# A change to a kernel

A Trainium2 kernel in raw Bass. Each change is traced through the code before it is run; then its result is given, and at the end why.

## The inputs

From the reference program:

~~~python
kernel_name = 'mk_sandwich_d1_jaxref_r4_061a62'
~~~

The reference program's inputs, by name, type and shape:

~~~text
L0_attn_hidden_states: float32 [2, 1024, 512]
L0_attn_w_qkv: float32 [512, 1536]
L0_attn_b_qkv: float32 [1536]
L0_attn_w_proj: float32 [512, 512]
L0_attn_b_proj: float32 [512]
L0_ffn_gate_w: float32 [8, 512]
L0_ffn_w1: float32 [8, 352, 512]
L0_ffn_w2: float32 [8, 512, 352]
L0_ffn_w3: float32 [8, 352, 512]
L0_ffn_sw1: float32 [352, 512]
L0_ffn_sw2: float32 [512, 352]
L0_ffn_sw3: float32 [352, 512]
L0_ffn_expert_bias: float32 [8]
~~~

## The kernel

This version passes the check below. Parts that the changes do not touch are left out, as marked.

~~~python
import math
from contextlib import ExitStack
import numpy as np
import concourse.bass as bass
from concourse import mybir
F32 = mybir.dt.float32
F32R = mybir.dt.float32r
BF16 = mybir.dt.bfloat16
U32 = mybir.dt.uint32
I32 = mybir.dt.int32
ALU = mybir.AluOpType
ACT = mybir.ActivationFunctionType
AXIS = mybir.AxisListType
P = 128
B, S, D = 2, 1024, 512
HEADS, HD = 16, 32
# ... lines 17 to 21 left out
CHUNKS = B * HALVES
TT = CH // P
QT = S // P
HID = 352
MT = 3
MROWS = [128, 128, HID - 256]
E = 8
EPS = 1e-5
MASKED = -1e30
QMID = 256
def slopes():
    start = 2.0 ** (-2.0 ** (-(math.log2(HEADS) - 3)))
    return np.array([start * start ** i for i in range(HEADS)], np.float32)
# ... lines 35 to 41 stand in the diff
    rel = np.where(c <= p, HD * (c - p), MASKED).astype(np.float32)
    pos_key = (P * (np.arange(8)[None, :] - 4) + p - QMID).astype(np.float32)
    pos_query = (-HD * (P * (np.arange(QT)[None, :] % 4) + p - QMID)).astype(np.float32)
    k, q = np.arange(P)[:, None], np.arange(P)[None, :]
    return {
        "rel": rel,
        "pos": np.concatenate([pos_key, pos_query], 1),
        "slopes": np.broadcast_to(slopes().reshape(GROUPS, 1, 4), (GROUPS, P, 4)).copy(),
        "ident": np.eye(P, dtype=np.float32),
        "future": np.where(k > q, np.float32(MASKED), np.float32(0)),
        "lists": np.broadcast_to(listed(), (P, LISTED)).copy(),
        "upper": np.where(k < q, np.float32(1), np.float32(0)),
    }
class Chain:
# ... lines 56 to 66 left out
    def count(self):
        return self.base + self.n
    def link(self, eng, ins):
        self.post(ins)
        eng.wait_ge(self.sem, self.count)
# ... lines 72 to 92 left out
    return 2 * (u % 2)
def score_bank(v, e):
    return 3 + (2 * v + e) % 3
MAX_AT = spread_maxima()
PROJ_AT = [6, 7, 9, 10]
ROOTS_AT = [17, 22]
MAX_BY = 1 + max(v for v in range(NS) if MAX_AT[v])
def group_of(v):
    pair, qc, _ = SCORE_UNITS[v]
    return 2 * pair + qc
GROUP_LAST = [max(v for v in range(NS) if group_of(v) == g) for g in range(4)]
GROUP_END = {v: g for g, v in enumerate(GROUP_LAST)}
TS = 256
# ... lines 106 to 127 stand in the diff
RING = 4
G_PARTS = ((slice(0, P), slice(0, MT - 1)), (slice(0, MROWS[-1]), slice(MT - 1, MT)))
def slot(u):
    return SEATED.index(u) % SEATS
def bank(u):
    return 2 * slot(u)
def used(u):
    return SEATED.index(u) + 1
def freed(u):
    return SEATED.index(u) // SEATS + 1
def root_of(c, n):
    return ROOTS.index((c, n)) + 1
def tail_bank(c, t):
# ... lines 141 to 143 left out
def build(nc, x_in, wqkv, bqk, bv, wp, bp, gate, fold, w1, w3, w2, sw1, sw3, sw2, eb,
          rel, pos, slp_in, ident_in, future_in, lists_in, upper_in, out):
    ctx = ExitStack()
    with ctx:
        def sem(name):
            return ctx.enter_context(nc.semaphore(name))
        def place(stack, name, shape, dt):
            return stack.enter_context(nc.sbuf_tensor(name, shape, dt))
# ... lines 152 to 156 left out
        ro_d = nc.dram_tensor("results_by_tile", (TILES * TS, D), BF16, kind="Internal").ap()
# ... lines 158 to 208 left out
        with ExitStack() as a:
            bp_c = place(a, "bp_c", [P, D], F32)
            x_c = place(a, "x_c", [P, TT, D], F32)
            y_c = [place(a, "y_c0", [P, TT, D], F32)]
# ... lines 213 to 223 left out
            lists = place(a, "lists", [P, LISTED], F32)
# ... lines 225 to 231 left out
            masked = place(a, "masked", [P, 2, TT, E], F32)
            weight = place(a, "weight", [P, CHUNKS, 2, TT], F32)
            rank_c = place(a, "rank_c", [P, CHUNKS, 1, TT, E], F32)
            row_c = place(a, "row_c", [P, 1, TT, E], F32)
            posf = place(a, "posf", [P, 2, TT], F32)
            counts = place(a, "counts", [P, E + 1], F32)
            step = place(a, "step", [P, 1, E], F32)
            more = place(a, "more", [P, 8, 8], F32)
            heldby = place(a, "heldby", [P, 1, E], F32)
            upto = place(a, "upto", [P, 8, 8], F32)
            ends = place(a, "ends", [P, 1, E], F32)
            firsts = place(a, "firsts", [P, 1, 1, E], F32)
            last_from = place(a, "last_from", [P, 1, 1, E], F32)
# ... lines 245 to 255 stand in the diff
            y_c += [place(a, f"y_c{n}", [P, TT, D], F32) for n in range(1, 3)]
            xT = place(a, "xT", [P, DC, CH], F32)
            xT_hi = place(a, "xT_hi", [P, DC, CH], F32R)
            xT_lo = place(a, "xT_lo", [P, DC, CH], F32R)
            g_c = place(a, "g_c", [P, MT, CH], F32)
# ... lines 261 to 267 stand in the diff
            with ExitStack() as raws:
                s13_raw = [place(raws, f"s13_raw{k}", [P, DC, HID], F32) for k in range(2)]
            g_hi = place(a, "g_hi", [P, MT, CH], F32R)
            g_lo = place(a, "g_lo", [P, MT, CH], F32R)
            ring += [place(a, f"ring{n}", [P, D], BF16) for n in range(1, RING)]
        with ExitStack() as a:
# ... lines 274 to 280 stand in the diff
                ro = place(t, "ro", [P, 2, 2, D], BF16)
# ... lines 282 to 288 stand in the diff
        gin_hi.append(g_hi)
        gin_lo.append(g_lo)
        iota_e = lists[:, 0:8].rearrange("p (a b e) -> p a b e", a=1, b=1)
# ... lines 292 to 297 stand in the diff
        ident_loaded = sem("ident_loaded")
        biases_in = sem("biases_in")
        mask_in = sem("mask_in")
        upper_in_place = sem("upper_in_place")
        ones_set = sem("ones_set")
        pads_in = sem("pads_in")
        waited_alone = sem("waited_alone")
        consts_b = sem("consts_b")
        routed_in = sem("routed_in")
        wraw_in = [sem(f"wraw_in{n}") for n in range(3)]
        w_hi_done = sem("w_hi_done")
        w_lo_done = sem("w_lo_done")
        ax_in = sem("ax_in")
# ... lines 311 to 352 left out
        c_x = sem("c_x")
# ... lines 354 to 356 left out
        c_chain = sem("c_chain")
        c_var = sem("c_var")
        c_std = sem("c_std")
        c_y1 = sem("c_y1")
        c_x1 = sem("c_x1")
# ... lines 362 to 373 left out
        tab_done = sem("tab_done")
        rows_done = sem("rows_done")
# ... lines 376 to 402 left out
        def wait_alone(eng, sem, value):
            eng.wait_ge(sem, value)
            eng.sem_inc(waited_alone, 1)
        @block.sync
        def _(sp):
# ... lines 408 to 428 left out
            sp.dma_start(pos_b[:, :], pos).then_inc(b_tab, 16)
# ... lines 430 to 438 left out
            def load_pair(it, par, pair):
# ... lines 440 to 443 left out
                heads = slice(2 * pair, 2 * pair + 2)
                for t, dst, halves in ((0, q_st[par], (0, 1, 0)), (1, k_st[par], (0, 0, 1))):
                    for r, l in enumerate(halves):
                        sp.dma_start(dst[HD * r:HD * (r + 1), heads, :].bitcast(F32),
# ... lines 448 to 537 left out
            sp.dma_start(x_c[:, :, :], x_chunks[0]).then_inc(c_x, 16)
# ... lines 539 to 555 left out
            sp.dma_start(gate_c[:, :, :], gate).then_inc(c_w, 16)
            sp.dma_start(fold_c[:, :], fold).then_inc(c_w, 16)
            sp.dma_start(eb_c[:, 0, :], eb).then_inc(c_w, 16)
            sp.dma_start(lists[:, :], lists_in).then_inc(c_w, 16)
            store_recips(STEPS - 1)
            def residual_out(n):
                sp.wait_ge(c_x1, n + 1)
                sp.dma_start(x1_d[n], x_c[:, :, :]).then_inc(x1_stored, 16)
            def residual_in(n):
                sp.wait_ge(c_xn, n)
                sp.wait_ge(x1_stored, 16 * n)
                sp.dma_start(x_c[:, :, :], x_chunks[n]).then_inc(c_x, 16)
# ... lines 568 to 590 left out
            sp.wait_ge(tab_done, 1)
# ... lines 592 to 594 left out
            def tile_in(s):
                row = sp.value_load(tab_r[0:1, s:s + 1], min_val=0, max_val=ROWS - TS)
                if s >= 3:
                    sp.wait_ge(e_first, MT * (s - 2))
                sp.dma_start_transpose(xsT[:, s % 3, :, :], xs_d[bass.ds(row, TS), :]
                                       ).then_inc(xs_in[s % 3], 16)
            def load_g(c):
                for k, g in ((0, gin_hi[c]), (1, gin_lo[c])):
                    for rows, tiles in G_PARTS:
                        sp.dma_start(g[rows, tiles, :].bitcast(F32), g_d[c, k, rows, tiles, :]
                                     ).then_inc(g_in[c], 16)
            def load_x1(c):
                sp.dma_start(x1_t[c % 2][:, :, :], x1_d[c]).then_inc(f_x1[c % 2], 16)
            def store_y(c, h):
                sp.wait_ge(f_out[h], c + 1)
                sp.dma_start(out_chunks[c, :, 2 * h:2 * h + 2, :],
                             y_t[c % 2][:, 2 * h:2 * h + 2, :]).then_inc(y_stored[c % 2], 16)
# ... lines 612 to 623 stand in the diff
                    sp.wait_ge(g_out, 16 * 4 * (CHUNKS - 1))
                    sp.dma_start(s2_raw[:, :, :], sw2.rearrange("m p n -> p m n")).then_inc(s2_in, 16)
                if s in (4, 6, 8):
                    load_g(s // 2 - 2)
                if s in (10, 12):
                    load_x1(s // 2 - 5)
            for c in range(CHUNKS):
                for h in range(2):
                    store_y(c, h)
                if c + 2 < CHUNKS:
                    load_x1(c + 2)
            for n in range(2):
                sp.wait_ge(y_stored[n], 16 * 2 * CHUNKS // 2)
        @block.gpsimd
        def _(pool):
# ... lines 639 to 651 left out
            for e in range(E + 1):
                pool.dma_start(xs_d[REGION * e:REGION * e + TS, :].rearrange("(h p) n -> p h n", p=P),
                               empty[:, :, :].to_broadcast([P, TS // P, D])).then_inc(pads_in, 16)
            pool.wait_ge(b_tab, 32)
            pool.wait_ge(a_xn, CHUNKS)
            def alibi_table(it, par, h):
                if not (isinstance(it, int) and it == 0 and h < 2):
                    wait_alone(pool, b_max, (it * 4 + h - 1) * QT)
                pool.tensor_scalar(alibi[h % 2][:, :], rel_b[:, :], slp[par][:, h:h + 1], None,
                                   ALU.mult).then_inc(b_alibi, 1)
            def tables(it, par, n):
# ... lines 663 to 667 left out
                for h in range(4):
                    last = pool.tensor_scalar(key_bias[par][:, h, :], pos_b[:, 0:8],
                                              slp[par][:, h:h + 1], None, ALU.mult)
# ... lines 671 to 688 left out
            def normalise_heads(c):
                for g in range(GROUPS):
                    if g == 0:
                        wait_alone(pool, c_att, 16 * (c + 1))
                    if g % 2 == 0:
                        wait_alone(pool, c_rec, 16 * 4 * (2 * c + g // 2 + 1))
                    pool.tensor_tensor(att_c[:, g, :], att_c[:, g, :], rec_c[:, g % 2, :], ALU.mult
                                       ).then_inc(c_mul, 1)
            normalise_heads(0)
            for k in range(2):
                pool.wait_ge(c_sraw[k], 16)
                pool.tensor_copy(s13_hi[:, k, :, :], s13_raw[k][:, :, :]).then_inc(c_shi, 1)
            normalise_heads(1)
            pool.wait_ge(b_pv, STEPS * NS)
# ... lines 703 to 715 stand in the diff
                        wait_alone(pool, c_place, c + 1)
                    for t in range(TT):
                        n = 2 * TT * c + TT * k + t
                        wait_alone(pool, c_xs, n + 1)
                        pool.indirect_dma_start(
                            out=xs_d[:, :],
                            out_offset=bass.IndirectOffsetOnAxis(place_c[:, c, k, t:t + 1], 0),
                            in_=ring[n % RING][:, :], in_offset=None).then_inc(xs_out[n % RING], 16)
                elif u[0] == "hid":
                    _, c, m = u
                    r = MROWS[m]
                    wait_alone(pool, c_ghi, c * MT + m + 1)
                    if c:
# ... lines 729 to 732 left out
            pool.wait_ge(ro_out[0], 16 * ((TILES + 1) // 2))
            pool.wait_ge(ro_out[1], 16 * (TILES // 2))
# ... lines 735 to 745 left out
        def _(act):
# ... lines 747 to 801 left out
            def root(n):
# ... lines 803 to 811 left out
            def act_step(it, par, maxima=True):
                for v in range(NS):
                    for n, at in enumerate(ROOTS_AT):
                        if not maxima and v == at:
                            root(n + 1)
# ... lines 817 to 831 left out
            def act_hidden(c, m):
                u = ("hid", c, m)
# ... lines 834 to 836 left out
                if t >= 2:
                    prev = ("hid", (t - 2) // MT, (t - 2) % MT)
# ... lines 839 to 844 left out
            def act_rows(c, k):
                act.wait_ge(c_weight, c + 1)
                act.wait_ge(c_xn, c + 1)
                for t in range(TT):
# ... lines 849 to 851 left out
                    act.activation(ring[n % RING][:, :], y_c[c % 3][:, t, :], ACT.Copy,
                                   scale=weight[:, c, k, t:t + 1]).then_inc(c_xs, 1)
            def act_experts():
                act.wait_ge(c_silu, MT * CHUNKS)
                for s in range(TILES):
# ... lines 857 to 868 left out
                expert_out(TILES - 1)
# ... lines 870 to 875 left out
            for u in PLAN:
                if u[0] == "tr":
                    _, c, h = u
                    if c and h == 0:
                        act.wait_ge(c_use, used(("gate", c - 1)))
# ... lines 881 to 885 left out
                elif u[0] == "hilo":
                    c = u[1]
                    for h in range(2):
                        v = ("tr", c, h)
                        act.wait_ge(c_free[slot(v)], freed(v))
                    if c:
                        act.wait_ge(c_use, used(("hid", c - 1, MT - 1)))
                    for d in range(DC):
                        act.copy(xT_hi[:, d, :], xT[:, d, :]).then_inc(c_xhi, 1)
                elif u[0] == "gate":
                    act.wait_ge(c_use, used(u))
                    act.copy(logT_c[:, :], ps[:, bank(u), :]).then_inc(c_free[slot(u)], 1)
                elif u[0] == "logits":
# ... lines 899 to 904 left out
                elif u[0] == "root":
                    root(root_of(*u[1:]))
                elif u[0] == "hid":
                    act_hidden(*u[1:])
                elif u[0] == "xs":
                    act_rows(*u[1:])
                elif u[0] == "experts":
# ... lines 912 to 922 left out
        def _(dve):
            ca = Chain(a_chain, A_CHAIN)
            cc = Chain(c_chain, None)
            def norm_a(c):
# ... lines 927 to 931 left out
                wait_alone(dve, a_chain, ca.count)
                for t in range(TT):
                    last = dve.bn_aggr(mv_a[:, t, :], st_a[:, t, :])
                ca.link(dve, last)
                dve.tensor_scalar(var_a[:, :], mv_a[:, :, 1], EPS, None, ALU.add).then_inc(a_var, 1)
                dve.wait_ge(a_std, c + 1)
                ca.link(dve, dve.reciprocal(rstd_a[:, :], std_a[:, :]))
                for t in range(TT):
                    last = dve.tensor_scalar(xn_a[:, t, :], x_a[:, t, :], mv_a[:, t, 0:1],
                                             rstd_a[:, t:t + 1], ALU.subtract, ALU.mult)
# ... lines 942 to 952 left out
            def row_max(it, u):
# ... lines 954 to 961 left out
                dve.tensor_tensor_reduce(
                    scores, scores,
                    alibi[h % 2][:, S - width:S], 1.0, -3e38, ALU.add, ALU.max,
                    rowmax[:, h, i:i + 1]).then_inc(b_max, 1)
            def shifts(it, par):
# ... lines 967 to 969 left out
                for h in range(4):
                    last = dve.scalar_tensor_tensor(
                        out=shift[:, h, :], in0=pos_b[:, 8:16], scalar=slp[par][:, h:h + 1],
                        in1=rowmax[:, h, :], op0=ALU.mult, op1=ALU.subtract)
# ... lines 974 to 978 left out
            def product_out(c, g):
                slot = g % 4
                if g < 8:
                    dve.wait_ge(a_hi, c * 8 + g + 1)
                    dve.scalar_tensor_tensor(
                        out=qk_out[:, slot, 1, :], in0=ps[:, 4 + slot, :],
                        scalar=bqk_a[:, g:g + 1], in1=qk_out[:, slot, 0, :],
                        op0=ALU.add, op1=ALU.subtract).then_inc(a_ev, 1)
                else:
                    dve.wait_ge(a_mm, c * 12 + g + 1)
                    dve.tensor_tensor(v_out[:, slot, :], ps[:, 4 + slot, :], bv_a[:, :],
                                      ALU.add).then_inc(a_ev, 1)
# ... lines 991 to 1039 left out
            def gathered():
                wait_alone(dve, c_chain, cc.count)
                for t in range(TT):
                    last = dve.bn_aggr(mv_c[:, t, :], st_c[:, t, :])
                cc.link(dve, last)
                dve.tensor_scalar(var_c[:, :], mv_c[:, :, 1], EPS, None, ALU.add).then_inc(c_var, 1)
            def inverted(n):
                dve.wait_ge(c_std, n)
                cc.link(dve, dve.reciprocal(rstd_c[:, :], std_c[:, :]))
            def normed(t, dst, src):
                return dve.tensor_scalar(dst, src, mv_c[:, t, 0:1], rstd_c[:, t:t + 1],
                                         ALU.subtract, ALU.mult)
            def proj_out(u):
                _, c, h = u
                y = y_c[c % 3]
# ... lines 1055 to 1057 left out
                for t in range(2 * h, 2 * h + 2):
                    last = dve.tensor_tensor(y[:, t, :], ps[:, bank(u) + t % 2, :], bp_c[:, :], ALU.add)
                last.then_inc(c_free[slot(u)], 1)
                wait_alone(dve, c_free[slot(u)], freed(u))
                for t in range(2 * h, 2 * h + 2):
                    last = dve.bn_stats(st_c[:, t, :], y[:, t, :])
                cc.post(last)
            def norm(c, n):
                y = y_c[c % 3]
                if n in (0, 4):
                    gathered()
                elif n == 1:
                    inverted(root_of(c, 0))
                    for t in range(TT):
# ... lines 1072 to 1079 stand in the diff
                elif n == 3:
                    wait_alone(dve, c_x1, c + 1)
                    for t in range(TT):
                        last = dve.bn_stats(st_c[:, t, :], x_c[:, t, :])
                    cc.post(last)
                else:
                    inverted(root_of(c, 1))
                    for t in range(TT):
                        last = normed(t, y[:, t, :], x_c[:, t, :])
                    last.then_inc(c_xn, 1)
            invert_sums(STEPS - 2)
            dve.wait_ge(c_wp, 32)
            for t in range(TT):
                dve.wait_ge(p_proj, t + 1)
                dve.tensor_tensor(y_c[0][:, t, :], ps[:, t % 3, :], bp_c[:, :], ALU.add
                                  ).then_inc(p_out, 1)
                wait_alone(dve, p_out, t + 1)
                last = dve.bn_stats(st_c[:, t, :], y_c[0][:, t, :])
            cc.post(last)
            for n in range(6):
                norm(0, n)
# ... lines 1101 to 1103 left out
            def route(c):
                v = ("logits", c)
# ... lines 1106 to 1108 left out
                cc.link(dve, dve.tensor_tensor(scb_c[:, :, :], sc_c[:, 0, :, :],
                                               eb_c[:, :, :].to_broadcast([P, TT, E]), ALU.add))
                for t in range(TT):
                    last = dve.max(top_c[:, t, :], scb_c[:, t, :])
                cc.post(last)
                wait_alone(dve, c_chain, cc.count)
                for t in range(TT):
                    last = dve.max_index(idx_c[:, t, :], top_c[:, t, :], scb_c[:, t, :])
                cc.link(dve, last)
                cc.link(dve, dve.tensor_copy(idxf_c[:, :, :, 0], idx_c[:, :, :]))
                cc.link(dve, dve.tensor_tensor(
                    hot[:, c, :, :, :], iota_e.to_broadcast([P, 2, TT, E]),
                    idxf_c[:, :, 0:2, :].rearrange("p t k o -> p k t o").to_broadcast([P, 2, TT, E]),
                    ALU.is_equal))
                dve.tensor_tensor(both[:, TT * c:TT * (c + 1), :], hot[:, c, 0, :, :], hot[:, c, 1, :, :],
                                  ALU.add).then_inc(c_both, 1)
                cc.link(dve, dve.tensor_tensor(masked[:, :, :, :], hot[:, c, :, :, :],
                                               sc_c[:, :, :, :].to_broadcast([P, 2, TT, E]), ALU.mult))
                dve.tensor_reduce(weight[:, c, :, :], masked[:, :, :, :], AXIS.X, ALU.add
                                  ).then_inc(c_weight, 1)
            def positions(c):
                u = ("rank", c)
                dve.wait_ge(c_use, used(u))
                dve.wait_ge(c_weight, c + 1)
                dve.tensor_tensor(rank_c[:, c, 0, :, :],
                                  ps[:, bank(u), 0:TT * E].rearrange("p (t e) -> p t e", e=E),
                                  region_e[:, 0, :, :].to_broadcast([P, TT, E]), ALU.add
                                  ).then_inc(c_free[slot(u)], 1)
                dve.wait_ge(c_free[slot(u)], freed(u))
                cc.link(dve, dve.tensor_tensor(masked[:, :, :, :], hot[:, c, :, :, :],
                                               rank_c[:, c, :, :, :].to_broadcast([P, 2, TT, E]), ALU.mult))
                cc.link(dve, dve.tensor_reduce(posf[:, :, :], masked[:, :, :, :], AXIS.X, ALU.add))
                dve.tensor_copy(place_c[:, c, :, :], posf[:, :, :]).then_inc(c_place, 1)
            def table():
                u = ("count",)
                dve.wait_ge(c_use, used(u))
                dve.memset(counts[:, E:E + 1], 0.0)
                dve.tensor_copy(counts[:, 0:E], ps[:, bank(u), 0:E]).then_inc(c_free[slot(u)], 1)
                dve.wait_ge(c_free[slot(u)], freed(u))
                dve.tensor_tensor(step[:, 0, :], counts[:, 1:E + 1], counts[:, 0:E], ALU.subtract)
                cc.link(dve, dve.tensor_tensor(
                    more[:, :, :], counts[:, 0:E].rearrange("p (e o) -> p e o", o=1)
                    .to_broadcast([P, 8, 8]), sizes_j, ALU.is_gt))
                cc.link(dve, dve.tensor_reduce(heldby[:, 0, :], more[:, :, :], AXIS.X, ALU.add))
                cc.link(dve, dve.tensor_tensor(upto[:, :, :], heldby[:, :, :].to_broadcast([P, 8, 8]),
                                               lower_e, ALU.mult))
# ... lines 1155 to 1177 stand in the diff
                dve.scalar_tensor_tensor(out=firsts[:, 0, 0, :], in0=firsts[:, 0, 0, :],
                                         scalar=float(TS), in1=region_e[:, 0, 0, :], op0=ALU.mult,
                                         op1=ALU.subtract)
                cc.link(dve, dve.scalar_tensor_tensor(
                    out=moved[:, 0, 0, :], in0=heldby[:, 0, :], scalar=float(TS), in1=counts[:, 0:E],
                    op0=ALU.mult, op1=ALU.subtract))
                cc.link(dve, dve.scalar_tensor_tensor(
                    out=last_from[:, 0, 0, :], in0=heldby[:, 0, :], scalar=float(TS),
                    in1=region_e[:, 0, 0, :], op0=ALU.mult, op1=ALU.add))
                cc.link(dve, dve.tensor_scalar(last_from[:, 0, 0, :], last_from[:, 0, 0, :], float(TS),
                                               None, ALU.subtract))
            def result_rows(c):
                wide = [P, TT, E]
                cc.link(dve, dve.tensor_tensor(row_c[:, 0, :, :], rank_c[:, c, 0, :, :],
                                               last_from[:, 0, :, :].to_broadcast(wide), ALU.is_ge))
                cc.link(dve, dve.tensor_tensor(row_c[:, 0, :, :], row_c[:, 0, :, :],
                                               moved[:, 0, :, :].to_broadcast(wide), ALU.mult))
                cc.link(dve, dve.tensor_tensor(row_c[:, 0, :, :], row_c[:, 0, :, :],
                                               rank_c[:, c, 0, :, :], ALU.add))
                cc.link(dve, dve.tensor_tensor(row_c[:, 0, :, :], row_c[:, 0, :, :],
                                               firsts[:, 0, :, :].to_broadcast(wide), ALU.add))
                cc.link(dve, dve.tensor_tensor(masked[:, :, :, :], hot[:, c, :, :, :],
                                               row_c[:, :, :, :].to_broadcast([P, 2, TT, E]), ALU.mult))
                cc.link(dve, dve.tensor_reduce(posf[:, :, :], masked[:, :, :, :], AXIS.X, ALU.add))
                dve.tensor_copy(result_c[:, c, :, :], posf[:, :, :]).then_inc(rows_done, 1)
                dve.wait_ge(rows_done, c + 1)
            def dve_hidden(c, m):
                u = ("hid", c, m)
# ... lines 1206 to 1211 left out
                dve.tensor_tensor(g_c[0:r, m, :], silu[0:r, t % 2, :], ps[0:r, bank(u) + 1, :],
                                  ALU.mult).then_inc(c_free[slot(u)], 1)
            def dve_experts():
                for s in range(TILES):
                    if s >= 2:
                        dve.wait_ge(e_down, 2 * (s - 1))
                    for m in range(MT):
                        n, r = MT * s + m, MROWS[m]
                        dve.wait_ge(e_silu, n + 1)
                        dve.tensor_tensor(gr[0:r, s % 2, m, :], sil[0:r, n % 4, :],
                                          ps[0:r, 4 + n % 4, TS:2 * TS], ALU.mult).then_inc(e_gr, 1)
# ... lines 1223 to 1232 left out
                expert_out(TILES - 1)
# ... lines 1234 to 1238 left out
            def final(c):
                y, x1 = y_t[c % 2], x1_t[c % 2]
# ... lines 1241 to 1247 left out
                cc.link(dve, last)
                dve.tensor_scalar(var_c[:, :], mv_c[:, :, 1], EPS, None, ALU.add).then_inc(f_chain, 1)
# ... lines 1250 to 1252 left out
                dve.scalar_tensor_tensor(out=nmr_c[:, :], in0=mv_c[:, :, 0], scalar=-1.0,
                                         in1=rstd_c[:, :], op0=ALU.mult, op1=ALU.mult
# ... lines 1255 to 1261 left out
                wait_alone(dve, f_norm, c + 1)
                for h in range(2):
                    if h:
                        dve.wait_ge(f_act, 2 * (c + 1))
                    for t in range(2 * h, 2 * h + 2):
                        last = dve.tensor_tensor(y[:, t, :], y[:, t, :], x1[:, t, :], ALU.add)
                    last.then_inc(f_out[h], 1)
            invert_sums(STEPS - 1)
            for n in range(2):
                dve.wait_ge(att_stored[n], 16 * STEPS)
            dve.wait_ge(sums_moved, 16 * 5 * STEPS)
            for u in PLAN:
                if u[0] == "proj":
# ... lines 1275 to 1280 stand in the diff
                        dve.tensor_tensor(xT_lo[:, d, :], xT[:, d, :], xT_hi[:, d, :], ALU.subtract
                                          ).then_inc(c_xlo, 1)
                elif u[0] == "route":
                    route(u[1])
                elif u[0] == "pos":
                    positions(u[1])
                elif u[0] == "table":
                    table()
                elif u[0] == "hid":
                    dve_hidden(*u[1:])
                elif u[0] == "experts":
                    dve_experts()
            for c in range(CHUNKS):
                final(c)
        @block.tensor
        def _(pe):
# ... lines 1297 to 1440 left out
            def shared_down(c):
                if c == 0:
                    pe.wait_ge(s2_done, 1)
                    pe.wait_ge(e_act, TILES)
                    pe.wait_ge(e_dve, TILES)
                if c >= 2:
                    pe.wait_ge(f_norm, c - 1)
                    pe.wait_ge(f_act, 2 * (c - 1))
                if c < CHUNKS - 1:
                    pe.wait_ge(g_in[c], 16 * 4)
                else:
                    pe.wait_ge(c_glo, MT * CHUNKS)
                for t in range(TT):
                    tok = slice(t * P, (t + 1) * P)
                    for m in range(MT):
                        r = MROWS[m]
                        hi, lo = gin_hi[c][0:r, m, tok], gin_lo[c][0:r, m, tok]
                        split_product(ps[:, tail_bank(c, t), :],
                                      [(hi, s2_hi[0:r, m, :]), (hi, s2_lo[0:r, m, :]),
                                       (lo, s2_hi[0:r, m, :])], start=m == 0, stop=False)
            def add_routed(c):
                pe.wait_ge(f_rows[c % 2], 16 * 2 * TT * (c // 2 + 1))
                for t in range(TT):
                    for k in range(2):
# ... lines 1465 to 1472 stand in the diff
                    n = 2 * s + h
                    if s >= 2:
                        pe.wait_ge((e_act, e_dve)[h], s - 1)
                    for m in range(MT):
                        r = MROWS[m]
                        last = pe.matmul(ps[:, n % 4, :], gr[0:r, s % 2, m, h * P:(h + 1) * P],
                                         w2r[0:r, bass.ds(e, 1), m, :].rearrange("p o n -> p (o n)"),
                                         start=m == 0, stop=m == MT - 1)
                    last.then_inc(e_down, 1)
            def experts():
                pe.wait_ge(tab_done, 1)
# ... lines 1484 to 1491 stand in the diff
                        if n >= 4:
                            pe.wait_ge(e_gr, n - 3)
                        for k in range(2):
                            for d in range(DC):
                                last = pe.matmul(
                                    ps[0:r, 4 + n % 4, k * TS:(k + 1) * TS],
                                    w13r[:, bass.ds(e, 1), k, d, m * P:m * P + r]
# ... lines 1499 to 1509 stand in the diff
            for u in PLAN:
                if u[0] == "experts":
                    experts()
                if u not in SEATED:
                    continue
                if SEATED.index(u) >= SEATS:
                    pe.wait_ge(c_free[slot(u)], freed(u) - 1)
                at = bank(u)
                if u[0] == "proj":
                    _, c, h = u
                    pe.wait_ge(c_mul, GROUPS * (c + 1))
                    for t in range(2 * h, 2 * h + 2):
                        for g in range(GROUPS):
                            last = pe.matmul(ps[:, at + t % 2, :], att_c[:, g, t * P:(t + 1) * P],
                                             wp_c[:, g, :], start=g == 0, stop=g == GROUPS - 1)
                elif u[0] == "tr":
                    _, c, h = u
                    pe.wait_ge(c_xn, c + 1)
                    for d in range(2 * h, 2 * h + 2):
                        for t in range(TT):
                            last = pe.transpose(ps[:, at + d % 2, t * P:(t + 1) * P],
                                                y_c[c % 3][:, t, d * P:(d + 1) * P], ident[:, :])
                elif u[0] == "gate":
                    for h in range(2):
                        v = ("tr", u[1], h)
# ... lines 1535 to 1540 left out
                elif u[0] == "logits":
                    v = ("gate", u[1])
# ... lines 1543 to 1547 left out
                elif u[0] == "rank":
# ... lines 1549 to 1555 left out
                    for k in range(TT * c + TT - 1):
                        after = max(0, k + 1 - TT * c)
                        last = pe.matmul(
                            ps[:, at, after * E:TT * E].rearrange("p (t e) -> p t e", e=E), ones_b[:, :],
                            both[:, k:k + 1, :].to_broadcast([P, TT - after, E]),
                            start=False, stop=k == TT * c + TT - 2)
                elif u[0] == "count":
# ... lines 1563 to 1567 left out
                    r = MROWS[m]
                    if m == 0:
                        pe.wait_ge(c_xlo, DC * (c + 1))
                        pe.wait_ge(c_slo, 2)
                    for k in range(2):
                        terms = []
                        for d in range(DC):
                            hi, lo = (s[:, k, d, m * P:m * P + r] for s in (s13_hi, s13_lo))
                            terms += [(hi, xT_hi[:, d, :]), (hi, xT_lo[:, d, :]), (lo, xT_hi[:, d, :])]
                        last = split_product(ps[0:r, at + k, :], terms)
                        if k == 0:
                            last.then_inc(c_first, 1)
                last.then_inc(c_use, 1)
# ... lines 1581 to 1592 stand in the diff
    get = {k: np.asarray(v) for k, v in inputs.items()}
    pad = MT * P - HID
    def columns(w):
        return np.ascontiguousarray(np.swapaxes(w, -1, -2))
    def rows_padded(w):
        w = columns(w)
        w = np.pad(w, [(0, 0)] * (w.ndim - 2) + [(0, pad), (0, 0)])
        return w.reshape(*w.shape[:-2], MT, P, D)
    b_qkv = get["L0_attn_b_qkv"]
    arrays = {
        "x": get["L0_attn_hidden_states"],
        "wqkv": get["L0_attn_w_qkv"],
        "bqk": columns(b_qkv[:2 * D].reshape(8, P)),
        "bv": np.broadcast_to(b_qkv[2 * D:], (P, D)),
        "wp": get["L0_attn_w_proj"],
        "bp": np.broadcast_to(get["L0_attn_b_proj"], (P, D)),
        "gate": np.pad(columns(get["L0_ffn_gate_w"]).reshape(DC, P, E).transpose(1, 0, 2),
                       [(0, 0), (0, 0), (0, HD - E)]),
        "fold": np.tile(np.eye(HD, E, dtype=np.float32), (P // HD, 1)),
# ... lines 1612 to 1617 left out
        "eb": np.broadcast_to(get["L0_ffn_expert_bias"], (P, E)),
        **constants(),
    }
    arrays = {k: np.ascontiguousarray(v) for k, v in arrays.items()}
# ... lines 1622 to 1628 left out
~~~

## The check

Each version is built for the chip and then run in the instruction-level simulator with its race detector on. The run must end, and the outputs must be finite and agree with the reference within bounds. A version can fail by a data race, a semaphore race, a deadlock, NaN or inf, wrong values, a read of memory that it has not written, or a refusal by the build. The simulator fills memory that was never written with NaN and refuses most reads of bytes that still belong to an earlier tile.

## Change 1, to the kernel above

~~~diff
--- before.py
+++ after.py
@@ -35,7 +35,8 @@
 def listed():
     e, n = np.arange(E), np.arange(8)
     return np.concatenate([e, TS + REGION * e, np.tile(TS * n, E),
-                           (n[None, :] <= e[:, None]).reshape(-1), np.arange(TILES)]).astype(np.float32)
+                           (n[None, :] <= e[:, None]).reshape(-1), np.arange(TILES),
+                           E ** np.arange(PACKED)]).astype(np.float32)
 def constants():
     p = np.arange(P)[:, None].astype(np.float32)
     c = np.arange(S)[None, :].astype(np.float32) - (S - P)
@@ -106,22 +107,24 @@
 TILES = (2 * B * S + E * (TS - 1)) // TS
 REGION = TS + B * S
 ROWS = E * REGION + TS
-LISTED = 8 + E + 64 + 64 + TILES
-PLAN = [("proj", 1, 0), ("proj", 1, 1), ("tr", 0, 0), ("tr", 0, 1), ("hilo", 0), ("gate", 0),
-        ("logits", 0), ("norm", 1, 0), ("root", 1, 0), ("route", 0), ("norm", 1, 1), ("x1", 1),
-        ("hid", 0, 0), ("rank", 0), ("pos", 0), ("heads", 2), ("xs", 0, 0), ("norm", 1, 3),
-        ("norm", 1, 4), ("root", 1, 1), ("norm", 1, 5), ("hid", 0, 1), ("xs", 0, 1),
-        ("proj", 2, 0), ("proj", 2, 1), ("hid", 0, 2), ("norm", 2, 0), ("root", 2, 0),
-        ("tr", 1, 0), ("tr", 1, 1), ("norm", 2, 1), ("x1", 2), ("heads", 3), ("hilo", 1), ("gate", 1),
-        ("logits", 1), ("route", 1), ("norm", 2, 3), ("norm", 2, 4), ("root", 2, 1), ("hid", 1, 0),
-        ("rank", 1), ("pos", 1), ("xs", 1, 0), ("norm", 2, 5), ("proj", 3, 0), ("proj", 3, 1),
-        ("xs", 1, 1), ("norm", 3, 0), ("root", 3, 0), ("hid", 1, 1), ("norm", 3, 1), ("x1", 3),
-        ("hid", 1, 2), ("norm", 3, 3), ("norm", 3, 4), ("root", 3, 1), ("tr", 2, 0), ("tr", 2, 1),
-        ("norm", 3, 5), ("hilo", 2), ("gate", 2), ("logits", 2), ("route", 2), ("hid", 2, 0),
-        ("rank", 2), ("pos", 2), ("xs", 2, 0), ("tr", 3, 0), ("tr", 3, 1), ("gate", 3),
-        ("logits", 3), ("route", 3), ("xs", 2, 1), ("hid", 2, 1), ("rank", 3), ("count",), ("pos", 3),
-        ("table",), ("xs", 3, 0), ("hid", 2, 2), ("hilo", 3), ("xs", 3, 1), ("hid", 3, 0),
-        ("hid", 3, 1), ("hid", 3, 2), ("experts",)]
+PACKED = 8
+WORDS = -(-TILES // PACKED)
+LISTED = 8 + E + 64 + 64 + TILES + PACKED
+PLAN = [("proj", 1, 0), ("tr", 0, 0), ("tr", 0, 1), ("hilo", 0), ("proj", 1, 1), ("gate", 0),
+        ("heads", 2), ("norm", 1, 0), ("root", 1, 0), ("hid", 0, 0), ("norm", 1, 1), ("logits", 0),
+        ("x1", 1), ("norm", 1, 3), ("norm", 1, 4), ("root", 1, 1), ("route", 0), ("hid", 0, 1),
+        ("norm", 1, 5), ("rank", 0), ("pos", 0), ("xs", 0, 0), ("hid", 0, 2), ("proj", 2, 0),
+        ("tr", 1, 0), ("tr", 1, 1), ("xs", 0, 1), ("hilo", 1), ("proj", 2, 1), ("gate", 1),
+        ("heads", 3), ("norm", 2, 0), ("root", 2, 0), ("hid", 1, 0), ("norm", 2, 1), ("logits", 1),
+        ("x1", 2), ("norm", 2, 3), ("norm", 2, 4), ("root", 2, 1), ("route", 1), ("hid", 1, 1),
+        ("norm", 2, 5), ("rank", 1), ("pos", 1), ("xs", 1, 0), ("hid", 1, 2), ("proj", 3, 0),
+        ("tr", 2, 0), ("tr", 2, 1), ("xs", 1, 1), ("hilo", 2), ("proj", 3, 1), ("gate", 2),
+        ("norm", 3, 0), ("root", 3, 0), ("hid", 2, 0), ("norm", 3, 1), ("logits", 2), ("x1", 3),
+        ("norm", 3, 3), ("norm", 3, 4), ("root", 3, 1), ("route", 2), ("hid", 2, 1), ("norm", 3, 5),
+        ("rank", 2), ("pos", 2), ("xs", 2, 0), ("hid", 2, 2), ("tr", 3, 0), ("tr", 3, 1),
+        ("xs", 2, 1), ("gate", 3), ("hilo", 3), ("logits", 3), ("route", 3), ("hid", 3, 0),
+        ("rank", 3), ("count",), ("pos", 3), ("table",), ("xs", 3, 0), ("hid", 3, 1), ("xs", 3, 1),
+        ("hid", 3, 2), ("experts",)]
 SEATED = [u for u in PLAN if u[0] in ("tr", "proj", "gate", "logits", "hid", "rank", "count")]
 ROOTS = [(0, 0), (0, 1)] + [u[1:] for u in PLAN if u[0] == "root"]
 SEATS = 4
@@ -245,11 +248,12 @@
             moved = place(a, "moved", [P, 1, 1, E], F32)
             past = place(a, "past", [P, TILES, E], F32)
             scaled = place(a, "scaled", [P, TILES, E], F32)
-            expert_f = place(a, "expert_f", [P, TILES], F32)
+            expert_f = place(a, "expert_f", [P, WORDS * PACKED], F32)
             start_f = place(a, "start_f", [P, TILES], F32)
             held_f = place(a, "held_f", [P, TILES], F32)
             row_f = place(a, "row_f", [P, TILES], F32)
-            tab_e = place(a, "tab_e", [P, TILES], I32)
+            weighed = place(a, "weighed", [P, WORDS, PACKED], F32)
+            tab_e = place(a, "tab_e", [P, WORDS], I32)
             tab_r = place(a, "tab_r", [P, TILES], I32)
             place_c = place(a, "place_c", [P, CHUNKS, 2, TT], U32)
             result_c = place(a, "result_c", [P, CHUNKS, 2, TT], U32)
@@ -261,7 +265,7 @@
             silu = place(a, "silu", [P, 2, CH], F32)
             logT_c = place(a, "logT_c", [P, CH], F32)
             ring = [place(a, "ring0", [P, D], BF16)]
-            place(a, "to_hole", [P, 256], F32)
+            place(a, "to_hole", [P, 240], F32)
             wp_c = place(a, "wp_c", [P, DC, D], F32)
             att_c = place(a, "att_c", [P, DC, CH], F32)
             rec_c = place(a, "rec_c", [P, 2, CH], F32)
@@ -274,7 +278,7 @@
             x1_t = [place(a, f"x1_t{n}", [P, TT, D], F32) for n in range(2)]
             res_t = [place(a, f"res_t{n}", [P, 2, TT, D], BF16) for n in range(2)]
             s2_raw = place(a, "s2_raw", [P, MT, D], F32)
-            place(a, "past_lists", [P, 2400], F32)
+            place(a, "past_lists", [P, 2456], F32)
             with ExitStack() as t:
                 xsT = place(t, "xsT", [P, 3, DC, TS], BF16)
                 gr = place(t, "gr", [P, 2, MT, TS], BF16)
@@ -282,7 +286,7 @@
             y_t = [place(a, f"y_t{n}", [P, TT, D], F32) for n in range(2)]
             gin_hi = [place(a, f"gin_hi{n}", [P, MT, CH], F32R) for n in range(CHUNKS - 1)]
             gin_lo = [place(a, f"gin_lo{n}", [P, MT, CH], F32R) for n in range(CHUNKS - 1)]
-            place(a, "past_gin", [P, 512], F32)
+            place(a, "past_gin", [P, 456], F32)
             s2_hi = place(a, "s2_hi", [P, MT, D], F32R)
             s2_lo = place(a, "s2_lo", [P, MT, D], F32R)
             sil = place(a, "sil", [P, 4, TS], F32)
@@ -292,6 +296,7 @@
         region_e = lists[:, 8:16].rearrange("p (a b e) -> p a b e", a=1, b=1)
         sizes_j = lists[:, 16:80].rearrange("p (e j) -> p e j", j=8)
         lower_e = lists[:, 80:144].rearrange("p (e f) -> p e f", f=8)
+        eights = lists[:, 144 + TILES:144 + TILES + PACKED].rearrange("p (w j) -> p w j", w=1)
         number_s = lists[:, 144:144 + TILES].rearrange("p (s o) -> p s o", o=1)
         ps = ctx.enter_context(nc.psum_tensor("ps", [P, 8, 512], F32))
         wraw_third = [wraw[:, 0, :, :], wraw[:, 1, :, :], wraw_v[:, :, :]]
@@ -612,12 +617,12 @@
             for s in range(3):
                 tile_in(s)
             for s in range(TILES):
+                if s + 3 < TILES:
+                    tile_in(s + 3)
                 sp.wait_ge(e_act, s + 1)
                 sp.wait_ge(e_dve, s + 1)
                 sp.dma_start(ro_d[TS * s:TS * (s + 1), :].rearrange("(h p) n -> p h n", p=P),
                              ro[:, s % 2, :, :]).then_inc(ro_out[s % 2], 16)
-                if s + 3 < TILES:
-                    tile_in(s + 3)
                 if s == 1:
                     sp.wait_ge(c_glo, MT * CHUNKS)
                     sp.wait_ge(x1_stored, 16 * CHUNKS)
@@ -703,13 +708,6 @@
             for u in PLAN:
                 if u[0] == "heads":
                     normalise_heads(u[1])
-                elif u[0] == "x1":
-                    wait_alone(pool, c_y1, u[1] + 1)
-                    wait_alone(pool, c_x, 16 * (u[1] + 1))
-                    for t in range(TT):
-                        last = pool.tensor_tensor(x_c[:, t, :], y_c[u[1] % 3][:, t, :], x_c[:, t, :],
-                                                  ALU.add)
-                    last.then_inc(c_x1, 1)
                 elif u[0] == "xs":
                     _, c, k = u
                     if k == 0:
@@ -1072,8 +1070,8 @@
                         last = normed(t, y[:, t, :], y[:, t, :])
                     last.then_inc(c_y1, 1)
                 elif n == 2:
-                    dve.wait_ge(c_x, 16)
-                    dve.wait_ge(c_y1, 1)
+                    dve.wait_ge(c_x, 16 * (c + 1))
+                    dve.wait_ge(c_y1, c + 1)
                     for t in range(TT):
                         last = dve.tensor_tensor(x_c[:, t, :], y[:, t, :], x_c[:, t, :], ALU.add)
                     last.then_inc(c_x1, 1)
@@ -1155,23 +1153,29 @@
                 cc.link(dve, dve.tensor_reduce(ends[:, 0, :], upto[:, :, :], AXIS.X, ALU.add))
                 cc.link(dve, dve.tensor_tensor(past[:, :, :], ends[:, :, :].to_broadcast([P, TILES, E]),
                                                number_s.to_broadcast([P, TILES, E]), ALU.is_le))
-                dve.tensor_reduce(expert_f[:, :], past[:, :, :], AXIS.X, ALU.add)
+                dve.memset(expert_f[:, TILES:], 0.0)
+                dve.tensor_reduce(expert_f[:, 0:TILES], past[:, :, :], AXIS.X, ALU.add)
                 cc.link(dve, dve.tensor_tensor(scaled[:, :, :], past[:, :, :],
                                                heldby[:, :, :].to_broadcast([P, TILES, E]), ALU.mult))
                 cc.link(dve, dve.tensor_reduce(start_f[:, :], scaled[:, :, :], AXIS.X, ALU.add))
                 cc.link(dve, dve.tensor_tensor(scaled[:, :, :], past[:, :, :],
                                                step[:, :, :].to_broadcast([P, TILES, E]), ALU.mult))
                 dve.tensor_reduce(held_f[:, :], scaled[:, :, :], AXIS.X, ALU.add)
-                dve.tensor_scalar(tab_e[:, :], expert_f[:, :], float(E - 1), None, ALU.min)
                 cc.link(dve, dve.tensor_tensor(row_f[:, :], number_s[:, :, 0], start_f[:, :],
                                                ALU.subtract))
                 cc.link(dve, dve.tensor_scalar(row_f[:, :], row_f[:, :], float(TS), float(TS),
                                                ALU.mult, ALU.add))
                 cc.link(dve, dve.tensor_scalar(held_f[:, :], held_f[:, :], counts[:, 0:1], None, ALU.add))
                 cc.link(dve, dve.tensor_tensor(row_f[:, :], row_f[:, :], held_f[:, :], ALU.min))
-                dve.scalar_tensor_tensor(
-                    out=tab_r[:, :], in0=expert_f[:, :], scalar=float(REGION), in1=row_f[:, :],
-                    op0=ALU.mult, op1=ALU.add).then_inc(tab_done, 1)
+                cc.link(dve, dve.scalar_tensor_tensor(
+                    out=tab_r[:, :], in0=expert_f[:, 0:TILES], scalar=float(REGION), in1=row_f[:, :],
+                    op0=ALU.mult, op1=ALU.add))
+                cc.link(dve, dve.scalar_tensor_tensor(
+                    out=weighed[:, :, :], in0=expert_f[:, :].rearrange("p (w j) -> p w j", w=WORDS),
+                    scalar=float(E - 1), in1=eights.to_broadcast([P, WORDS, PACKED]), op0=ALU.min,
+                    op1=ALU.mult))
+                cc.link(dve, dve.tensor_reduce(held_f[:, 0:WORDS], weighed[:, :, :], AXIS.X, ALU.add))
+                dve.tensor_copy(tab_e[:, :], held_f[:, 0:WORDS]).then_inc(tab_done, 1)
             def result_rule():
                 cc.link(dve, dve.tensor_tensor(firsts[:, 0, 0, :], ends[:, 0, :], heldby[:, 0, :],
                                                ALU.subtract))
@@ -1275,6 +1279,8 @@
                     proj_out(u)
                 elif u[0] == "norm":
                     norm(*u[1:])
+                elif u[0] == "x1":
+                    norm(u[1], 2)
                 elif u[0] == "hilo":
                     for d in range(DC):
                         dve.wait_ge(c_xhi, DC * u[1] + d + 1)
@@ -1465,8 +1471,6 @@
                         last = pe.matmul(ps[:, tail_bank(c, t), :], identb[:, :],
                                          res_t[c % 2][:, k, t, :], start=False, stop=k == 1)
                     last.then_inc(f_sum, 1)
-            def expert_number(s):
-                return pe.value_load(tab_e[0:1, s:s + 1], min_val=0, max_val=E - 1)
             def expert_down(s, e):
                 pe.wait_ge(e_gr, MT * (s + 1))
                 for h in range(2):
@@ -1484,8 +1488,11 @@
                 pe.wait_ge(routed_in, 16 * 3 * E)
                 for k in range(SEATS):
                     pe.wait_ge(c_free[k], len([u for u in SEATED if slot(u) == k]))
-                e = expert_number(0)
                 for s in range(TILES):
+                    if s % PACKED == 0:
+                        word = pe.value_load(tab_e[0:1, s // PACKED:s // PACKED + 1], min_val=0,
+                                             max_val=E ** PACKED - 1)
+                    e = (word >> (3 * (s % PACKED))) & (E - 1)
                     pe.wait_ge(xs_in[s % 3], 16 * (s // 3 + 1))
                     for m in range(MT):
                         n, r = MT * s + m, MROWS[m]
@@ -1499,11 +1506,9 @@
                                     .rearrange("p o n -> p (o n)"),
                                     xsT[:, s % 3, d, :], start=d == 0, stop=d == DC - 1)
                         last.then_inc(e_first, 1)
-                        if m == 1 and s + 1 < TILES:
-                            following = expert_number(s + 1)
                     if s:
                         expert_down(s - 1, previous)
-                    previous, e = e, following
+                    previous = e
                 expert_down(TILES - 1, previous)
                 pe.wait_ge(e_gr, MT * TILES)
             pe.wait_ge(p_out, TT)
@@ -1581,12 +1586,13 @@
                 if u[0] == "proj" and u[2] == 1:
                     pe.wait_ge(c_use, used(u))
                     pe.sem_inc(c_proj, 1)
-            shared_down(0)
-            shared_down(1)
-            for c in range(CHUNKS):
+            for c in range(2):
+                shared_down(c)
+            for c in range(2):
                 add_routed(c)
-                if c + 2 < CHUNKS:
-                    shared_down(c + 2)
+            for c in range(2, CHUNKS):
+                shared_down(c)
+                add_routed(c)
 def kernel(**inputs):
     import concourse.bacc as _bacc
     from concourse.bass_utils import run_bass_kernel_spmd as _run
~~~

### Trace

1. Hunks in order.
 - `listed` gains 8 powers of 8. `PACKED`, `WORDS` and `LISTED` change.
 - `PLAN` is reordered, and with it `SEATED`, slots and banks.
 - `expert_f`, `weighed`, `tab_e` and three pads change size.
 - `eights` is a new view.
 - SP issues `tile_in(s + 3)` before the `e_act`/`e_dve` waits.
 - Pool loses its `x1` block, and DVE runs `norm(c, 2)` for every chunk.
 - `table` packs expert numbers. PE loads words and shifts them.
 - The PE tail order of `shared_down`/`add_routed` changes.

2. Packed list. TILES = (4096 + 2040)//256 = 23 and WORDS = 3. The list offsets are 0, 8, 16, 80, 144, then 167 to 175. `eights` is `lists[:, 167:175]`, which `lists_in` fills by the load of `[P, LISTED]`. Its view shape [P,1,8] broadcasts to [P,3,8], the way `iota_e` is broadcast. Closed.

3. Packed values. Element 23 of `expert_f` has its own writer, `dve.memset(expert_f[:, TILES:], 0.0)`. Elements 0 to 22 come from the reduce. `weighed` = min(expert, 7) · 8^j. The largest word is 7·(8^8−1)/7 = 16777215, below 2^24, so the fp32 sum and the copy to I32 are exact. Tile 22 is word 2, j = 6, shift 18; tile 8 is word 1, shift 0. Overflow does not occur.

4. Ordering inside `table`. The memset and the reduce into `expert_f` carry no increment of their own. Several later `cc.link` waits on later DVE instructions stand before the reads, and the old readers of `expert_f` had the same kind of distance. `held_f[:, 0:WORDS]` is overwritten only after the linked `row_f` min read it. `tab_r` is linked before `weighed`, so `tab_done` from the last `tensor_copy` covers both tables for SP and PE. Input shapes match: [P,24] viewed as [P,3,8].

5. PE word use. `pe.wait_ge(tab_done, 1)` precedes the loads. At s = 8 a new word is loaded while `previous` still derives from word 0. Is it stale? The old code also held two loaded values (`e`, `following`), and `value_load` returns a value. `(word >> ...) & (E - 1)` lies in 0..7, so `bass.ds(e, 1)` stays in range. Whether the builder lowers `>>` and `&` on such a value is not printed; this is a residual risk.

6. Space. With 32-byte rounding: `lists` 672 to 704 (+32), `expert_f` 96 to 96, `weighed` +96, `tab_e` 96 to 32 (−64). The net is +64, and `to_hole` shrinks by 16·4 = 64, so `wp_c` and all after it stay put. `past_lists` grows by 224, more than 64, so `xsT` keeps clear of the tables. `past_gin` shrinks by 224, so `s2_hi` is unmoved.

7. Does the extra shift of `gin` hurt? Relative to the first stack it moves 160 bytes up. y_t + gin = 53248 bytes equals `y_c1` through `logT_c`, so if the starts were level the tail of `gin_lo[2]` touches 160 bytes of `ring0`. That tail is loaded at s = 8, after tiles of `xs_d` were consumed; the scatter out of `ring` had to finish before them. The SP waits at lines 592 to 594 are left out, but the tile contents depend on them. The other shifted bytes of `gin` lie over `xT`, `xT_hi`, `xT_lo`, `g_c`, `silu` and `logT_c`, whose last use precedes `c_glo` = 12, waited at s = 1. Closed on the printed lines.

8. `tile_in` move. At iteration s it waits `e_first` ≥ 3(s+1), which is tile s read out of slot s%3. At s = 0 this is `e_first` 3 for tile 3, slot 0; at s = 19, 60 for tile 22. Can it block a store PE needs? PE finishing tile s needs `e_gr` 3s−1, then `e_down` of tile s−3 and `expert_down(s-2)`, which waits for evacuation of tile s−4. Those `ro` writes need stores of tile s−6 or so, already issued. No cycle. `xs_in[s%3]` has one transfer in flight, since PE waited on the earlier one.

9. `x1` on DVE. Removed Pool waits: `c_y1` c+1 and `c_x` 16(c+1); DVE now has both. For c = 1: `c_x` 32 comes from `residual_in(1)`, after `c_xn` 1 and `x1_stored` 16, so neither the store nor old reads of `x_c` overlap. `norm(c, 3)` waits `c_x1` c+1, and `residual_out` waits the same. The later write of `y` is behind this on DVE and through `c_std`.

10. Seats. The first indices are proj10 0, tr00 1, tr01 2, proj11 3, gate0 4, hid00 5, logits0 6, hid01 7, rank0 8, hid02 9, proj20 10, tr10 11, tr11 12, proj21 13. tr10 (slot 3) needs hid01 freed and `c_xn` 2; DVE reaches norm15 right after hid01. tr11 (slot 0) needs pos0. proj21 (slot 1) needs hid02. Each is earlier on DVE. At the end: hid30 34, rank3 35, count 36, hid31 37, hid32 38. count needs gate3, hid31 needs logits3, and rank3 needs tr31. No cycle. In each slot PE waits for k releases before unit k+1, so increments cannot swap.

11. Single buffers under the new order.
 - `xT_hi`: hilo c waits use of hid(c−1,2), which precedes it each time.
 - `xT`: before tr(c), ACT has run hid(c−1,0), which follows `c_xlo` on PE.
 - `logT_c`: logits(c) precedes gate(c+1).
 - Scores `sc_c`: xs(c,0), waiting `c_weight`, precedes logits(c+1).
 - `st_c`: proj(c+1,0) follows norm(c,5).
 - `att_c`: heads 2 and 3 follow proj11 and proj21.
 - `y_c[0]` for chunk 3 follows xs(0,1); its exact wait is left out (1055 to 1057).

12. Does every engine keep unit order? Rings by n: xs 00, 01, 10 … 31 in order; hid 00 … 32 in order; roots are recomputed from `PLAN`. ACT root10 precedes hid00, and DVE norm10 precedes hid00, so neither waits on the other backwards.

13. Tail. sd0, sd1, ar0, ar1, then sd2 waits `f_norm` 1 and `f_act` 2, coming from final(0), which needs only ar0. sd3 waits `f_norm` 2 and `f_act` 4 from final(1), after ar1. `f_sum` still rises chunk by chunk. The start=True of shared_down(2) clears a bank only after chunk 0 was read, in line with the Trainium skill's PSUM page on first matmuls clearing a whole bank. No fault.

14. Weighing. No printed line yields a fault. The riskiest new access is `gin_lo[2]` and `xsT` after the layout shift, closed by the equal 64-byte compensation and the late load at s = 8. Next is the packed word, closed by 16777215 < 2^24 and `tab_done`. The forecast is a pass, with doubt left for omitted waits and for lowering the shift and mask.

Verdict before the run: it passes the check (chance of passing: 80 in 100).

### Result

The version passed the check. It also gave the right result on a Trainium2 chip.

## Why change 1 passed

A near version failed with a data race:

~~~text
RaceCondition: Single-core race (core 0)
WRITE(result_c) without proper synchronization with prior op WRITE(xsT) that updates xs_in0 to 64, but this WRITE only waited on xs_in0 >= 48. The prior op is SDMA packets on HWDGE queue of SP (qSPDynamicHW) engines 0,1,2,3,4,5,6,7,8,9,10,11,12,13,14,15 (#336 on engine 0).
Prior Instruction I-860 :  SP DmaTransposeAnt out=[dt.bfloat16@xsT_set:[[3072, 128], [256, 4], [1, 256]]] in=[dt.bfloat16@rows_by_expert_set:R[SP_tmp_858][[512, 256], [1, 512]]] tile_src_rows=16 tile_src_cols=128  update:S[xs_in0]+=16
[cut]
~~~

From that version to this one:

~~~diff
--- before.py
+++ after.py
@@ -266,5 +266,5 @@
             logT_c = place(a, "logT_c", [P, CH], F32)
             ring = [place(a, "ring0", [P, D], BF16)]
-            place(a, "to_hole", [P, 256], F32)
+            place(a, "to_hole", [P, 240], F32)
             wp_c = place(a, "wp_c", [P, DC, D], F32)
             att_c = place(a, "att_c", [P, DC, CH], F32)
@@ -279,5 +279,5 @@
             res_t = [place(a, f"res_t{n}", [P, 2, TT, D], BF16) for n in range(2)]
             s2_raw = place(a, "s2_raw", [P, MT, D], F32)
-            place(a, "past_lists", [P, 2400], F32)
+            place(a, "past_lists", [P, 2456], F32)
             with ExitStack() as t:
                 xsT = place(t, "xsT", [P, 3, DC, TS], BF16)
@@ -287,5 +287,5 @@
             gin_hi = [place(a, f"gin_hi{n}", [P, MT, CH], F32R) for n in range(CHUNKS - 1)]
             gin_lo = [place(a, f"gin_lo{n}", [P, MT, CH], F32R) for n in range(CHUNKS - 1)]
-            place(a, "past_gin", [P, 512], F32)
+            place(a, "past_gin", [P, 456], F32)
             s2_hi = place(a, "s2_hi", [P, MT, D], F32R)
             s2_lo = place(a, "s2_lo", [P, MT, D], F32R)
~~~

The easiest break is in the layout. With each buffer rounded up to 32 bytes, `lists` grows 32 bytes and `weighed` adds 96, while `tab_e` gives back 64. `result_c`, the last table before `y_c`, therefore sits 64 bytes higher. The later stack reuses this space: its pad `past_lists` decides where `xsT` begins. `place(a, "past_lists", [P, 2456], F32)` moves `xsT` up 56·4 = 224 bytes, more than 64.

The near version kept 2400. Its message names the pair: the write of `result_c` against the transpose into `xsT` that brings `xs_in0` to 64. That is the fourth load of slot 0, tile 9; the write had waited only for 48, tile 6. The two names are logically unrelated, so no wait was meant to order them. The overlap is likely the last 64 of `result_c`'s 128 bytes, if the old starts were level.

The other two pads keep later buffers in place: `to_hole` drops 64 bytes, so `wp_c` stays, and `past_gin` drops 224, so `s2_hi` stays. The deciding rule comes from the code and the message: buffers sharing bytes, one written by an SP DMA and the other by DVE, need disjoint ranges or a wait. The Trainium skill says a DMA's data has landed only at the full semaphore count, so 48 proves nothing about tile 9.

The trace in hindsight. The forecast was right. Step 6 decided it: 64 bytes of table growth against 224 bytes in `past_lists`, which recounts correctly and is exactly what the near version lacked.

Step 14 is false where it says the `xsT` and `gin_lo[2]` access is "closed by the equal 64-byte compensation". The 64 bytes in `to_hole` hold `wp_c` in place; `xsT` is cleared by the 224 bytes in `past_lists`.

Step 7 rested on left-out SP waits and on assumed level starts, step 11 partly on left-out waits for `y_c`, and step 5 left the lowering of `>>` and `&` open. The pass settles the lowering. It also shows no race reported for the `ring0` overlap, and the chip run gave the right result.

To carry over. When a change grows tables under a hand-padded layout reused by a later stack, add up the rounded byte growth and check that the later stack's first buffer past those tables (here `xsT`, after its pad) moves at least as far, and that the other pads restore the alignments meant to stay.
